# A change to a kernel

A Trainium2 kernel in Tile for eight cores. Each change is traced through the code before it is run; then its result is given, and at the end why.

## The reference

~~~python
import numpy as np
import jax
import jax.numpy as jnp
def _softmax(x, axis=-1):
    return jax.nn.softmax(x, axis=axis)
def _gelu(x):
    return jax.nn.gelu(x, approximate=True)
def _silu(x):
    return jax.nn.silu(x)
def _sigmoid(x):
    return jax.nn.sigmoid(x)
def _layernorm(x, axis=-1, eps=1e-05):
    m = jnp.mean(x, axis=axis, keepdims=True)
    v = jnp.var(x, axis=axis, keepdims=True)
    return (x - m) / jnp.sqrt(v + eps)
def _scatter_add(tgt, idx, src, axis=0):
    return tgt.at[idx].add(src)
def _segment_sum(src, seg, n):
    return jax.ops.segment_sum(src, seg, n)
kernel_name = 'mk_adaln_d1_jaxref_r4_e0b12a'
def setup_float32(seed: int=0):
    np.random.seed(seed)
    _w = jnp.asarray
    def _L0_attn_setup():
        import jax, jax.numpy as jnp
        import numpy as np
        key = jax.random.key(0)
        k1, k2, k3 = jax.random.split(key, 3)
        N, S, D = (8, 512, 256)
        x = jax.random.normal(k1, (N, S, D), dtype=jnp.float32)
        std = np.sqrt(2.0 / D).astype(np.float32)
        w_lhs = jax.random.normal(k2, (1, 1, D), dtype=jnp.float32) * std
        w_rhs = jax.random.normal(k3, (1, 1, D), dtype=jnp.float32) * std
        return {'x': x, 'w_lhs': w_lhs, 'w_rhs': w_rhs}
    _L0_attn_in = _L0_attn_setup()
    def _L0_ffn_setup():
        import jax, jax.numpy as jnp
        import numpy as np
        HIDDEN = 256
        INTER = 1024
        key = jax.random.key(0)
        k1, k2, k3, k4, k5 = jax.random.split(key, 5)
        hidden_states = jax.random.normal(k1, (4, 512, HIDDEN), dtype=jnp.float32)
        W1 = jax.random.normal(k2, (HIDDEN, INTER), dtype=jnp.float32) * (1.0 / np.sqrt(HIDDEN))
        b1 = jax.random.normal(k3, (INTER,), dtype=jnp.float32) * 0.02
        W2 = jax.random.normal(k4, (INTER, HIDDEN), dtype=jnp.float32) * (1.0 / np.sqrt(INTER))
        b2 = jax.random.normal(k5, (HIDDEN,), dtype=jnp.float32) * 0.02
        return {'hidden_states': hidden_states, 'W1': W1, 'b1': b1, 'W2': W2, 'b2': b2}
    _L0_ffn_in = _L0_ffn_setup()
    _L0_c = _w((lambda *s: np.random.randn(*s).astype(np.float32) * 0.05)(8, 256))
    _L0_wmod = _w((lambda *s: np.random.randn(*s).astype(np.float32) * 0.05)(256, 6 * 256) * 256 ** (-0.5))
    _d = {'L0_attn_x': _L0_attn_in['x'], 'L0_attn_w_lhs': _L0_attn_in['w_lhs'], 'L0_attn_w_rhs': _L0_attn_in['w_rhs'], 'L0_ffn_W1': _L0_ffn_in['W1'], 'L0_ffn_b1': _L0_ffn_in['b1'], 'L0_ffn_W2': _L0_ffn_in['W2'], 'L0_ffn_b2': _L0_ffn_in['b2'], 'L0_c': _L0_c, 'L0_wmod': _L0_wmod}
    _x0 = _d['L0_attn_x']
    _d['L0_attn_x'] = jax.random.normal(jax.random.fold_in(jax.random.key(0), 1), (8, 1024, 256), dtype=_x0.dtype)
    del _x0
    return _d
def reference_float32(L0_attn_x, L0_attn_w_lhs, L0_attn_w_rhs, L0_ffn_W1, L0_ffn_b1, L0_ffn_W2, L0_ffn_b2, L0_c, L0_wmod):
    def _L0_attn_ref(x, w_lhs, w_rhs):
        import jax, jax.numpy as jnp
        import numpy as np
        lhs = x * w_lhs
        rhs = x * w_rhs
        scores = jnp.einsum('nsd,ntd->nst', lhs, rhs)
        attn = jax.nn.softmax(scores, axis=2)
        return jnp.einsum('nst,ntd->nsd', attn, x)
    def _L0_ffn_ref(hidden_states, W1, b1, W2, b2):
        import jax, jax.numpy as jnp
        import numpy as np
        HIDDEN = 256
        INTER = 1024
        h = jax.nn.relu(jnp.einsum('bsh,hi->bsi', hidden_states, W1) + b1)
        return jnp.einsum('bsi,ih->bsh', h, W2) + b2
    x = L0_attn_x
    mod = (_silu(L0_c) @ L0_wmod).reshape(L0_c.shape[0], 6, 1, -1)
    sa, ca, ga, sb, cb, gb = (mod[:, 0], mod[:, 1], mod[:, 2], mod[:, 3], mod[:, 4], mod[:, 5])
    ga = (2 * (ga >= 0) - 1) * jnp.maximum(jnp.abs(ga), 0.25)
    gb = (2 * (gb >= 0) - 1) * jnp.maximum(jnp.abs(gb), 0.25)
    h = _layernorm(x, axis=-1) * (1 + ca) + sa
    x = x + ga * _L0_attn_ref(h, L0_attn_w_lhs, L0_attn_w_rhs)
    h = _layernorm(x, axis=-1) * (1 + cb) + sb
    x = x + gb * _L0_ffn_ref(h, L0_ffn_W1, L0_ffn_b1, L0_ffn_W2, L0_ffn_b2)
    return x
_drawn_inputs = setup_float32
def setup_float32(seed=0):
    import zlib
    import numpy as np
    out = dict(_drawn_inputs(seed))
    spreads = {}
    factors = {'L0_attn_w_lhs': 8.0, 'L0_attn_w_rhs': 8.0, 'L0_ffn_b1': 8.0, 'L0_ffn_b2': 8.0}
    for name, (base, spread) in spreads.items():
        noise = np.random.default_rng([zlib.crc32(name.encode()), seed]).standard_normal(out[name].shape)
        drawn = base * np.exp(spread * noise) if base else spread * noise
        out[name] = jnp.asarray(drawn.astype(out[name].dtype))
    for name, factor in factors.items():
        out[name] = (out[name] * factor).astype(out[name].dtype)
    return out
def setup_inputs():
    return {k: jnp.asarray(v).astype(jnp.bfloat16) for k, v in setup_float32(0).items()}
def reference(**inputs):
    out = reference_float32(**{k: v.astype(jnp.float32) for k, v in inputs.items()})
    return jax.tree.map(lambda v: v.astype(jnp.bfloat16), out)
~~~

## The kernel

This version passes the check below. Lines that stand in the diff are not repeated here, as marked.

~~~python
from concourse import bass, mybir
from concourse.libnrt import PhysicalAddress, logical_to_physical_core_id, get_dma_mask_from_physical
from concourse.masks import make_identity
ET = mybir.EngineType
ALU = mybir.AluOpType
ACT = mybir.ActivationFunctionType
AX = mybir.AxisListType
BF = mybir.dt.bfloat16
F32 = mybir.dt.float32
def input_shard_spec():
    return {"L0_attn_x": (("core_a", "core_b", "hbm"), None, None),
            "L0_c": (("core_a", "core_b", "hbm"), None)}
def gather_to_rank0(tc, cc, srcs, slots, ov):
    nc = tc.nc
    for arm in tc.SwitchCoreId(engines=[ET.Pool, ET.SP], n=256):
        base = arm.logical - arm.logical % 8
        r = arm.logical % 8
        node = arm.pa.node_id
        root = PhysicalAddress.from_phys(logical_to_physical_core_id(base, node), node)
        if r == 0:
            cc.wait_entry_barrier(synchronizes=[])
            total = 0
            for q in range(1, 8):
                total += bin(get_dma_mask_from_physical(logical_to_physical_core_id(base + q, node), root.phys)).count("1")
            for j in range(len(srcs)):
                nc.sync.dma_start(out=ov[:, 0, j, :], in_=srcs[j][:])
                cc.wait_inc(cc.sems[j], total, acquire=[slots[j][:]])
                nc.sync.dma_start(out=ov[:, 1:8, j, :], in_=slots[j][:, 1:8, :])
        else:
            mask = get_dma_mask_from_physical(arm.pa.phys, root.phys)
            for j in range(len(srcs)):
                cc.remote_dma(slots[j][:, r, :], srcs[j][:], remote_sem=cc.sems[j],
                              pid=root.pnc, routing_id=root.rid, dma_engine_mask=mask)
def kernel(tc, ins, outs):
# ... lines 35 to 48 stand in the diff
            with tc.manual_schedule(engines={ET.PE, ET.Activation, ET.DVE, ET.Pool, ET.SP}):
                cT = cp.tile([128, 2], BF, name="cT")
# ... lines 51 to 71 stand in the diff
                zero = cp.tile([128, 512], BF, name="zero")
                nc.vector.memset(zero[:], 0.0)
                ident = cp.tile([128, 128], BF, name="ident")
                make_identity(nc, ident[:])
                eps = cp.tile([128, 1], F32, name="eps")
                nc.vector.memset(eps[:], 1e-5)
                one = cp.tile([128, 1], F32, name="one")
# ... lines 79 to 101 stand in the diff
                    nc.scalar.activation(out=rs[q][:], in_=rs[q][:], func=ACT.Exp, scale=-0.5)
                u = cp.tile([128, 2], F32, name="u")
                ua = cp.tile([128, 2], F32, name="ua")
# ... lines 105 to 111 stand in the diff
                nc.scalar.activation(out=th[:], in_=th[:], func=ACT.Exp, scale=-1.0)
                nc.gpsimd.tensor_tensor(out=u[:], in0=wlr[:, 0, :], in1=wlr[:, 1, :], op=ALU.mult)
                nc.gpsimd.tensor_scalar(out=sgn[:], in0=u[:], scalar1=0.0, scalar2=2.0, op0=ALU.is_ge, op1=ALU.mult)
                nc.gpsimd.tensor_tensor(out=sc[:], in0=th[:], in1=cT[:], op=ALU.mult)
# ... lines 116 to 134 stand in the diff
                stats(2, 3)
                rstd(1)
                nc.scalar.activation(out=ua[:], in_=ua[:], func=ACT.Ln)
                nc.scalar.activation(out=ua[:], in_=ua[:], func=ACT.Exp, scale=0.5)
                pm = columns(0)
                normalise(0)
# ... lines 141 to 148 stand in the diff
                nb = [cp.tile([128, 1], F32, name=f"nb{h}") for h in range(2)]
                def transposes(h):
                    pts = [psT.tile([128, 512], BF, name=f"ptx{h}{k}", tag="t") for k in range(2)]
                    for j in range(4):
                        for k in range(2):
                            nc.tensor.transpose(pts[k][:, j * 128:(j + 1) * 128], xn[h * 4 + j][:, k * 128:(k + 1) * 128], ident[:])
# ... lines 155 to 292 stand in the diff
                x2 = [cp.tile([128, 256], BF, name=f"x2{i}") for i in range(NB)]
                s2 = [cp.tile([128, 6], F32, name=f"s2{i}") for i in range(NB)]
                lc = cp.tile([128, NB], F32, name="lc")
                rl = cp.tile([128, NB], F32, name="rl")
                m2 = cp.tile([128, NB, 2], F32, name="m2")
                r2 = cp.tile([128, NB], F32, name="r2")
                po = [None] * NB
                def attend(i):
# ... lines 301 to 307 stand in the diff
                        nc.vector.tensor_scalar(out=lc[:, i:i + 1], in0=po[i][:, 256:257], scalar1=1e-37, scalar2=None, op0=ALU.max)
                    nc.vector.reciprocal(out=rl[:, pair[0]:pair[1] + 1], in_=lc[:, pair[0]:pair[1] + 1])
                    after_sums()
                    for i in pair:
                        nc.vector.scalar_tensor_tensor(out=row256(x1, i), in0=po[i][:, 0:256], scalar=rl[:, i:i + 1], in1=row256(xg, i),
                                                       op0=ALU.mult, op1=ALU.add)
                        if i == pair[0]:
                            after_first()
                    for i in pair:
                        nc.vector.bn_stats(out=s2[i][:], in_=row256(x1, i))
# ... lines 318 to 324 stand in the diff
                    nc.scalar.activation(out=r2[:, sl], in_=r2[:, sl], func=ACT.Exp, scale=-0.5)
                def centre(g):
                    for i in (2 * g, 2 * g + 1):
                        nc.vector.tensor_scalar(out=x2[i][:], in0=row256(x1, i), scalar1=m2[:, i, 0:1], scalar2=r2[:, i:i + 1],
                                                op0=ALU.subtract, op1=ALU.mult)
                def turn(g):
                    p2 = psT.tile([128, 2, 256], BF, name=f"p2{g}", tag="t")
                    for k in range(2):
                        for q in range(2):
# ... lines 334 to 340 stand in the diff
                        ph = psA.tile([128, 256], F32, name=f"ph{g}{n}", tag="a")
                        for k in range(2):
                            nc.tensor.matmul(ph[:], lhsT=w1[:, k, n * 128:(n + 1) * 128], rhs=x2T[:, k, g * 256:(g + 1) * 256], start=(k == 0), stop=(k == 1))
                        if e == "A":
                            nc.scalar.activation(out=hs[g][:, n, :], in_=ph[:], func=ACT.Relu, bias=b1[:, n:n + 1], scale=1.0)
                        else:
                            nc.vector.tensor_scalar(out=hs[g][:, n, :], in0=ph[:], scalar1=b1[:, n:n + 1], scalar2=0.0, op0=ALU.add, op1=ALU.max)
                def ffn2_into(i, pf):
                    g, q = i // 2, i % 2
                    for n in range(8):
                        nc.tensor.matmul(pf[:], lhsT=hs[g][:, n, q * 128:(q + 1) * 128], rhs=w2g[:, n, :], start=(n == 0), stop=(n == 7))
                def finish(i, pf):
                    nc.vector.tensor_tensor(out=res[i][:], in0=pf[:], in1=row256(xb, i), op=ALU.add)
                def ffn2(i):
                    pf = psV.tile([128, 256], F32, name=f"pf{i}", tag="v")
                    ffn2_into(i, pf)
                    finish(i, pf)
                okb = cp.tile([128, NB], BF, name="okb")
                col1 = cp.tile([128, 1], BF, name="col1")
# ... lines 360 to 366 stand in the diff
                    return pk
                def report(pk):
                    with nc.allow_low_precision(reason="a count of at most 1024"):
                        nc.vector.tensor_reduce(out=count[:], in_=pk[:], axis=AX.X, op=ALU.add)
                def true_max():
                    with tc.For_i(0, NB) as i:
                        c128, c256 = bass.ds(i * 128, 128), bass.ds(i * 256, 256)
                        Pr = wp.tile([128, 1024], BF, name="Pr")
                        nm = wp.tile([128, 2], F32, name="nm")
                        ps = []
                        for n in range(2):
                            p_ = psA.tile([128, 512], F32, name=f"M{n}", tag="a")
                            for k in range(2):
                                nc.tensor.matmul(p_[:], lhsT=bT[:, k, c128], rhs=aT[n][:, k, :], start=(k == 0), stop=(k == 1))
                            nc.vector.tensor_reduce(out=nm[:, n:n + 1], in_=p_[:], axis=AX.X, op=ALU.max, negate=True)
                            ps.append(p_)
                        nc.vector.tensor_tensor(out=nm[:, 0:1], in0=nm[:, 0:1], in1=nm[:, 1:2], op=ALU.min)
                        for n in range(2):
                            nc.scalar.activation(out=Pr[:, n * 512:(n + 1) * 512], in_=ps[n][:], func=ACT.Exp, bias=nm[:, 0:1], scale=1.0)
                        pt = psT.tile([128, NB, 128], BF, name="Mt", tag="t")
                        for t in range(NB):
                            nc.tensor.transpose(pt[:, t, :], Pr[:, t * 128:(t + 1) * 128], ident[:])
                        PT = wp.tile([128, NB, 128], BF, name="PT")
# ... lines 390 to 396 stand in the diff
                        nc.vector.scalar_tensor_tensor(out=xq[:], in0=pq[:, 0:256], scalar=rq[:], in1=xg[:, c256], op0=ALU.mult, op1=ALU.add)
                        sq = wp.tile([128, 6], F32, name="sq")
                        nc.vector.bn_stats(out=sq[:], in_=xq[:])
                        mq = wp.tile([128, 2], F32, name="mq")
                        nc.vector.bn_aggr(out=mq[:], in_=sq[:])
                        rr = wp.tile([128, 1], F32, name="rr")
                        nc.scalar.activation(out=rr[:], in_=mq[:, 1:2], func=ACT.Ln, bias=eps[:])
# ... lines 404 to 410 stand in the diff
                        pz = psT.tile([128, 2, 128], BF, name="pz", tag="t")
                        for k in range(2):
# ... lines 413 to 419 stand in the diff
                scales(0)
                attend(2)
                attend(3)
                residual(1)
                scales(1)
                centre(0)
                attend(4)
                attend(5)
                turn(0)
                residual(2)
                scales(2)
                centre(1)
                attend(6)
                attend(7)
                ffn1(0, range(0, 4), "AAAA")
                pk = []
                residual(3, after_sums=lambda: (in_range(), pk.append(tally())), after_first=lambda: report(pk[0]))
                ffn1(0, range(4, 6), "AA")
                turn(1)
                ffn1(0, range(6, 8), "DD")
                scales(3)
                pf01 = [psV.tile([128, 256], F32, name=f"pf{i}", tag="v") for i in range(2)]
                for i in range(2):
                    ffn2_into(i, pf01[i])
                good = nc.values_load(count[0:1, 0:1], min_val=0, max_val=1024)
                with tc.If(good < 1024):
                    true_max()
                    ffn1(0, range(8), "ADADADAD")
                    for i in range(2):
                        ffn2_into(i, pf01[i])
                centre(2)
                finish(0, pf01[0])
                finish(1, pf01[1])
                centre(3)
                turn(2)
                for g in range(1, 4):
                    ffn1(g, range(0, 4), "ADAD")
                    if g == 1:
                        turn(3)
# ... lines 459 to 462 stand in the diff
~~~

## The check

Each version is built for the chip and then run in the instruction-level simulator with its race detector on. The run must end, and the outputs must be finite and agree with the reference within bounds. A version can fail by a data race, a semaphore race, a deadlock, NaN or inf, wrong values, a read of memory that it has not written, or a refusal by the build. The simulator fills memory that was never written with NaN and refuses most reads of bytes that still belong to an earlier tile. Tile gives a tile its slot at its first write; tiles of one tag take their slots in the order in which the code first writes them, while other ready work may be reordered; a deadlock over slots is found when the kernel is built. The race detector takes semaphore waits and drains, with what follows from them, as order. Queue order serves between TensorE's matmuls and transposes, except in the row-tile case below; on another engine it does not order a compute instruction's write after an earlier compute instruction's read, whatever the distance. It also counts as data races, when nothing orders them, two engines on one PSUM bank and 32-partition quadrant, reads included; two matmuls from different row tiles of one tiling mode into one bank and quadrant; and two Pool instructions in which different Q7 cores both read or both write the same 16 partitions, the cores being counted from each operand's start partition. A wait on an engine's compute instruction covers its earlier compute instructions. Most reads of SBUF or PSUM bytes last written under another tensor's name are refused, padding included.

## Change 1, to the kernel above

~~~diff
--- before.py
+++ after.py
@@ -35,14 +35,15 @@
     nc = tc.nc
     x, out = ins["L0_attn_x"], outs[0]
     NB = 8
-    TOP, SHIFT, VSCALE = 84.0, 70.0, 2.0 ** -10
+    TOP, SHIFT, VSCALE = 84.0, 78.0, 2.0 ** -10
     ov = out[:, :, :].rearrange("r (p j) d -> p r j d", j=NB)
     xv = x[0, :, :].rearrange("(p j) d -> p j d", j=NB)
     with tc.sbuf_pool(name="const", bufs=1) as cp, \
             tc.sbuf_pool(name="work", bufs=2) as wp, \
-            tc.psum_pool(name="psA", bufs=4) as psA, \
             tc.psum_pool(name="psV", bufs=2) as psV, \
             tc.psum_pool(name="psT", bufs=2) as psT:
+        psS_scope = tc.psum_pool(name="psS", bufs=2)
+        psS = psS_scope.__enter__()
         slots = [cp.tile([128, 8, 256], BF, name=f"ev{j}") for j in range(NB)]
         res = [cp.tile([128, 256], BF, name=f"res{j}") for j in range(NB)]
         with tc.collective(replica_groups=[list(range(8))], shared_outs=[e[:] for e in slots], sems=NB) as cc:
@@ -51,21 +52,22 @@
                 wlr = cp.tile([128, 2, 2], BF, name="wlr")
                 nc.scalar.dma_start(out=cT[:], in_=ins["L0_c"][0, :].rearrange("(k p) -> p k", p=128))
                 nc.scalar.preload_act_table_set("natural_log_exp_and_others")
-                xa = [cp.tile([128, 4, 256], BF, name=f"xa{h}") for h in range(2)]
+                xa = cp.tile([128, 8, 256], BF, name="xa")
                 wm = [cp.tile([128, 2, 512], BF, name=f"wm{h}") for h in range(3)]
                 wmv = ins["L0_wmod"][:, :].rearrange("(k p) n -> p k n", p=128)
                 w1 = cp.tile([128, 2, 1024], BF, name="w1")
                 w2 = cp.tile([128, 8, 256], BF, name="w2")
                 b1 = cp.tile([128, 8], BF, name="b1")
-                b2r = cp.tile([1, 256], BF, name="b2r")
-                nc.sync.dma_start(out=xa[0][:], in_=xv[:, 0:4, :])
+                b2 = cp.tile([128, 2], BF, name="b2")
+                nc.sync.dma_start(out=xa[:, 0:2, :], in_=xv[:, 0:2, :])
+                nc.sync.dma_start(out=xa[:, 2:4, :], in_=xv[:, 2:4, :])
                 nc.sync.dma_start(out=wlr[:, 0, :], in_=ins["L0_attn_w_lhs"][0, 0, :].rearrange("(k p) -> p k", p=128))
                 nc.sync.dma_start(out=wlr[:, 1, :], in_=ins["L0_attn_w_rhs"][0, 0, :].rearrange("(k p) -> p k", p=128))
                 nc.sync.dma_start(out=wm[0][:], in_=wmv[:, :, 0:512])
-                nc.sync.dma_start(out=xa[1][:], in_=xv[:, 4:8, :])
+                nc.sync.dma_start(out=xa[:, 4:8, :], in_=xv[:, 4:8, :])
                 nc.sync.dma_start(out=wm[1][:], in_=wmv[:, :, 512:1024])
                 nc.sync.dma_start(out=wm[2][:], in_=wmv[:, :, 1024:1536])
-                nc.sync.dma_start(out=b2r[:], in_=ins["L0_ffn_b2"][:].rearrange("(o d) -> o d", o=1))
+                nc.sync.dma_start(out=b2[:], in_=ins["L0_ffn_b2"][:].rearrange("(k p) -> p k", p=128))
                 nc.sync.dma_start(out=w2[:], in_=ins["L0_ffn_W2"][:, :].rearrange("(k p) n -> p k n", p=128))
                 nc.sync.dma_start(out=w1[:], in_=ins["L0_ffn_W1"][:, :].rearrange("(k p) n -> p k n", p=128))
                 nc.sync.dma_start(out=b1[:], in_=ins["L0_ffn_b1"][:].rearrange("(k p) -> p k", p=128))
@@ -79,23 +81,22 @@
                 nc.vector.memset(one[:], 1.0)
                 ones = cp.tile([128, 128], BF, name="ones")
                 nc.gpsimd.memset(ones[:], 1.0)
-                vv = [cp.tile([128, 257], BF, name=f"v{i}") for i in range(NB)]
-                for i in range(NB):
-                    nc.gpsimd.memset(vv[i][:, 256:257], 0.5 * VSCALE)
-                pw = psA.tile([128, 512], F32, name="pw", tag="a")
+                vv = cp.tile([128, NB, 257], BF, name="vv")
+                nc.gpsimd.memset(vv[:, :, 256:257], VSCALE)
+                pw = psS.tile([128, 2, 512], F32, name="pw", tag="a")
                 for n in range(11):
-                    nc.tensor.matmul(pw[:], lhsT=zero[:, 0:128], rhs=zero[:], start=True, stop=True)
+                    nc.tensor.matmul(pw[:, 0, :], lhsT=zero[:, 0:128], rhs=zero[:], start=True, stop=True)
                 st = cp.tile([128, 8, 6], F32, name="st")
                 mv = cp.tile([128, 8, 2], F32, name="mv")
                 rs = [cp.tile([128, 2], F32, name=f"rs{q}") for q in range(4)]
                 xn = [cp.tile([128, 256], BF, name=f"xn{i}") for i in range(NB)]
                 def stats(*blocks):
                     for i in blocks:
-                        nc.vector.bn_stats(out=st[:, i, :], in_=xa[i // 4][:, i % 4, :])
+                        nc.vector.bn_stats(out=st[:, i, :], in_=xa[:, i, :])
                     for i in blocks:
                         nc.vector.bn_aggr(out=mv[:, i, :], in_=st[:, i, :])
                 def normalise(i):
-                    nc.vector.tensor_scalar(out=xn[i][:], in0=xa[i // 4][:, i % 4, :], scalar1=mv[:, i, 0:1],
+                    nc.vector.tensor_scalar(out=xn[i][:], in0=xa[:, i, :], scalar1=mv[:, i, 0:1],
                                             scalar2=rs[i // 2][:, i % 2:i % 2 + 1], op0=ALU.subtract, op1=ALU.mult)
                 def rstd(q):
                     nc.scalar.activation(out=rs[q][:], in_=mv[:, 2 * q:2 * q + 2, 1], func=ACT.Ln, bias=eps[:])
@@ -105,7 +106,6 @@
                 sgn = cp.tile([128, 2], F32, name="sgn")
                 th = cp.tile([128, 2], F32, name="th")
                 sc = cp.tile([128, 2], BF, name="sc")
-                scb = cp.tile([128, 2, 128], BF, name="scb")
                 nc.gpsimd.tensor_scalar(out=th[:], in0=cT[:], scalar1=-80.0, scalar2=None, op0=ALU.max)
                 nc.scalar.activation(out=th[:], in_=th[:], func=ACT.Exp, scale=-1.0)
                 nc.scalar.activation(out=th[:], in_=th[:], func=ACT.Ln, bias=one[:])
@@ -116,19 +116,13 @@
                 nc.gpsimd.tensor_scalar(out=sgn[:], in0=sgn[:], scalar1=1.0, scalar2=None, op0=ALU.subtract)
                 nc.gpsimd.tensor_tensor(out=ua[:], in0=u[:], in1=sgn[:], op=ALU.mult)
                 nc.gpsimd.tensor_scalar(out=ua[:], in0=ua[:], scalar1=1e-37, scalar2=None, op0=ALU.max)
-                for k in range(2):
-                    nc.gpsimd.tensor_copy(out=scb[:, k, :], in_=sc[:, k:k + 1].to_broadcast([128, 128]))
-                modT = cp.tile([128, 4, 2], F32, name="modT")
-                def columns(half):
-                    base = half * 3
-                    pm = psV.tile([128, 4], F32, name=f"pm{half}", tag="v")
-                    for v in range(2):
-                        for h in range(2):
-                            col = v * 2 + h
-                            off = (base + v) * 256 + h * 128
-                            for k in range(2):
-                                nc.tensor.matmul(pm[:, col:col + 1], lhsT=wm[off // 512][:, k, off % 512:off % 512 + 128],
-                                                 rhs=sc[:, k:k + 1], start=(k == 0), stop=(k == 1))
+                mod = cp.tile([128, 6, 2], F32, name="mod")
+                def columns(h):
+                    pm = psV.tile([128, 4], F32, name=f"pm{h}", tag="v")
+                    for col in range(4):
+                        for k in range(2):
+                            nc.tensor.matmul(pm[:, col:col + 1], lhsT=wm[h][:, k, col * 128:(col + 1) * 128],
+                                             rhs=sc[:, k:k + 1], start=(k == 0), stop=(k == 1))
                     return pm
                 stats(0, 1)
                 rstd(0)
@@ -141,8 +135,9 @@
                 normalise(1)
                 normalise(2)
                 normalise(3)
-                nc.vector.tensor_tensor(out=modT[:, 0, :], in0=pm[:, 0:2], in1=ua[:], op=ALU.mult)
-                nc.vector.scalar_tensor_tensor(out=modT[:, 1, :], in0=pm[:, 2:4], scalar=1.0, in1=ua[:], op0=ALU.add, op1=ALU.mult)
+                ab = cp.tile([128, 2, 2], F32, name="ab")
+                nc.vector.tensor_tensor(out=ab[:, 0, :], in0=pm[:, 0:2], in1=ua[:], op=ALU.mult)
+                nc.vector.scalar_tensor_tensor(out=ab[:, 1, :], in0=pm[:, 2:4], scalar=1.0, in1=ua[:], op0=ALU.add, op1=ALU.mult)
                 aT = [cp.tile([128, 2, 512], BF, name=f"aT{h}") for h in range(2)]
                 bT = cp.tile([128, 2, 1024], BF, name="bT")
                 sq = [cp.tile([128, 2, 512], BF, name=f"sq{h}") for h in range(2)]
@@ -155,138 +150,133 @@
                     return pts
                 def fill_a(h, k, pts, engine):
                     if engine == "A":
-                        nc.scalar.activation(out=aT[h][:, k, :], in_=pts[k][:], func=ACT.Identity, bias=modT[:, 0, k:k + 1], scale=modT[:, 1, k:k + 1])
+                        nc.scalar.activation(out=aT[h][:, k, :], in_=pts[k][:], func=ACT.Identity, bias=ab[:, 0, k:k + 1], scale=ab[:, 1, k:k + 1])
                     else:
-                        nc.vector.tensor_scalar(out=aT[h][:, k, :], in0=pts[k][:], scalar1=modT[:, 1, k:k + 1], scalar2=modT[:, 0, k:k + 1],
+                        nc.vector.tensor_scalar(out=aT[h][:, k, :], in0=pts[k][:], scalar1=ab[:, 1, k:k + 1], scalar2=ab[:, 0, k:k + 1],
                                                 op0=ALU.mult, op1=ALU.add)
                 def fill_b(h, k):
                     nc.vector.tensor_scalar(out=bT[:, k, h * 512:(h + 1) * 512], in0=aT[h][:, k, :], scalar1=sgn[:, k:k + 1], scalar2=None, op0=ALU.mult)
                 def norms(h):
-                    pn = psT.tile([128, 512], F32, name=f"pn{h}", tag="t")
+                    pn = psV.tile([128, 512], F32, name=f"pn{h}", tag="v")
                     for k in range(2):
                         nc.tensor.matmul(pn[:], lhsT=ones[:], rhs=sq[h][:, k, :], start=(k == 0), stop=(k == 1))
                     return pn
                 def largest(h, pn):
                     nc.vector.tensor_reduce(out=nb[h][:], in_=pn[:], axis=AX.X, op=ALU.max, negate=True)
-                P = [cp.tile([128, 1024], BF, name=f"P{i}") for i in range(NB)]
-                S = {}
-                def scores(i, n):
-                    ps = psA.tile([128, 512], F32, name=f"S{i}{n}", tag="a")
+                P = cp.tile([128, NB, 1024], BF, name="P")
+                def scores(ps, half, i, n):
                     for k in (1, 0):
-                        nc.tensor.matmul(ps[:], lhsT=bT[:, k, i * 128:(i + 1) * 128],
-                                         rhs=aT[n][:, k, :], start=(k == 1), stop=(k == 0))
-                    S[i, n] = ps
-                def exponent(i, n, shift):
-                    nc.scalar.activation(out=P[i][:, n * 512:(n + 1) * 512], in_=S[i, n][:], func=ACT.Exp, bias=shift[:], scale=1.0)
+                        nc.tensor.matmul(ps[:, half, :], lhsT=bT[:, k, i * 128:(i + 1) * 128], rhs=aT[n][:, k, :],
+                                         start=(k == 1), stop=(k == 0))
+                def pair_scores(i, n):
+                    ps = psS.tile([128, 2, 512], F32, name=f"S{i}{n}", tag="a")
+                    for q in range(2):
+                        scores(ps, q, i + q, n)
+                    return ps
+                def pair_exponent(i, n, ps, shift):
+                    nc.scalar.activation(out=P[:, i:i + 2, n * 512:(n + 1) * 512], in_=ps[:], func=ACT.Exp, bias=shift[:], scale=1.0)
+                def whole_row(i, shift):
+                    ps = psS.tile([128, 2, 512], F32, name=f"S{i}", tag="a")
+                    for n in range(2):
+                        scores(ps, n, i, n)
+                    nc.scalar.activation(out=P[:, i, :], in_=ps[:].rearrange("p a b -> p (a b)"), func=ACT.Exp, bias=shift[:], scale=1.0)
                 pts = transposes(0)
                 fill_a(0, 0, pts, "A")
                 fill_a(0, 1, pts, "D")
                 fill_b(0, 1)
                 fill_b(0, 0)
                 nc.gpsimd.tensor_tensor(out=sq[0][:], in0=aT[0][:], in1=aT[0][:], op=ALU.mult)
-                for i in range(4):
-                    scores(i, 0)
+                s00 = pair_scores(0, 0)
+                s20 = pair_scores(2, 0)
                 junk = cp.tile([128, 256], F32, name="junk")
                 nm7 = cp.tile([128, 1], F32, name="nm7")
-                nr7 = cp.tile([128, 1], F32, name="nr7")
-                r7 = rs[3][:, 1:2]
-                x7 = xa[1][:, 3, :]
                 stats(4, 5)
-                nc.scalar.activation(out=junk[:], in_=x7, func=ACT.Copy, scale=-1.0 / 256, accum_out=nm7[:])
-                nc.scalar.activation(out=junk[:], in_=x7, func=ACT.Square, bias=nm7[:], accum_out=nr7[:])
+                nc.scalar.activation(out=junk[:], in_=xa[:, 7, :], func=ACT.Copy, scale=-1.0 / 4096, accum_out=nm7[:])
+                nc.scalar.activation(out=junk[:], in_=xa[:, 7, :], func=ACT.Square, scale=1.0 / 16, bias=nm7[:], accum_out=mv[:, 7, 1:2])
+                nc.vector.tensor_copy(out=mod[:, 0:2, :].rearrange("p a b -> p (a b)"), in_=pm[:])
                 rstd(2)
                 stats(6)
-                nc.scalar.activation(out=r7, in_=nr7[:], func=ACT.Ln, bias=eps[:], scale=1.0 / 256)
-                nc.scalar.activation(out=r7, in_=r7, func=ACT.Exp, scale=-0.5)
-                nc.scalar.activation(out=rs[3][:, 0:1], in_=mv[:, 6, 1:2], func=ACT.Ln, bias=eps[:])
-                nc.scalar.activation(out=rs[3][:, 0:1], in_=rs[3][:, 0:1], func=ACT.Exp, scale=-0.5)
-                nc.scalar.activation(out=nr7[:], in_=nm7[:], func=ACT.Copy, scale=r7)
-                nc.scalar.activation(out=xn[7][:], in_=x7, func=ACT.Identity, scale=r7, bias=nr7[:])
-                for i in (4, 5, 6):
+                nc.vector.tensor_scalar(out=mv[:, 7, 0:1], in0=nm7[:], scalar1=-16.0, scalar2=None, op0=ALU.mult)
+                rstd(3)
+                for i in (4, 5):
                     normalise(i)
                 pn = norms(0)
+                for i in (6, 7):
+                    normalise(i)
                 largest(0, pn)
                 nC0 = cp.tile([128, 1], F32, name="nC0")
                 nc.vector.tensor_scalar(out=nC0[:], in0=nb[0][:], scalar1=TOP, scalar2=-SHIFT, op0=ALU.add, op1=ALU.min)
-                for i in range(4):
-                    exponent(i, 0, nC0)
-                prs = []
-                def row(h):
-                    pr = psV.tile([128, 512], F32, name=f"pr{h}", tag="v")
-                    for k in range(2):
-                        nc.tensor.matmul(pr[:], lhsT=scb[:, k, :], rhs=wm[h][:, k, :], start=(k == 0), stop=(k == 1))
-                    prs.append(pr)
-                row(0)
+                pair_exponent(0, 0, s00, nC0)
+                pm = columns(1)
+                nc.vector.tensor_copy(out=mod[:, 2:4, :].rearrange("p a b -> p (a b)"), in_=pm[:])
                 pts = transposes(1)
-                row(1)
                 fill_a(1, 1, pts, "D")
-                fill_a(1, 0, pts, "D")
-                nc.vector.tensor_tensor(out=sq[1][:], in0=aT[1][:], in1=aT[1][:], op=ALU.mult)
-                scores(0, 1)
-                scores(1, 1)
+                fill_a(1, 0, pts, "A")
+                nc.vector.tensor_tensor(out=sq[1][:, 1, :], in0=aT[1][:, 1, :], in1=aT[1][:, 1, :], op=ALU.mult)
+                nc.scalar.activation(out=sq[1][:, 0, :], in_=aT[1][:, 0, :], func=ACT.Square)
+                pair_exponent(2, 0, s20, nC0)
+                pm = columns(2)
+                nc.vector.tensor_copy(out=mod[:, 4:6, :].rearrange("p a b -> p (a b)"), in_=pm[:])
+                s01 = pair_scores(0, 1)
                 pn = norms(1)
+                largest(1, pn)
+                nC1 = cp.tile([128, 1], F32, name="nC1")
+                okC = cp.tile([128, 1], F32, name="okC")
+                nc.vector.tensor_scalar(out=nC1[:], in0=nb[1][:], scalar1=TOP, scalar2=nC0[:], op0=ALU.add, op1=ALU.min)
                 fill_b(1, 1)
                 fill_b(1, 0)
-                largest(1, pn)
-                nC1 = cp.tile([128, 1], F32, name="nC1")
-                nc.vector.tensor_scalar(out=nC1[:], in0=nb[1][:], scalar1=TOP, scalar2=nC0[:], op0=ALU.add, op1=ALU.min)
-                nC0b = cp.tile([128, 1], F32, name="nC0b")
-                okC = cp.tile([128, 1], F32, name="okC")
-                nc.vector.tensor_scalar(out=nC0b[:], in0=nb[1][:], scalar1=nb[0][:], scalar2=0.5, op0=ALU.add, op1=ALU.mult)
-                nc.vector.tensor_scalar(out=nC0b[:], in0=nC0b[:], scalar1=TOP, scalar2=nC0[:], op0=ALU.add, op1=ALU.min)
-                nc.vector.tensor_tensor(out=okC[:], in0=nC0b[:], in1=nC0[:], op=ALU.is_equal)
-                def gate(src, name):
-                    mag = cp.tile([128, 256], F32, name=name + "m")
-                    nc.vector.tensor_scalar(out=mag[:], in0=src, scalar1=-1.0, scalar2=None, op0=ALU.mult)
-                    sg_ = cp.tile([128, 256], F32, name=name + "s")
-                    nc.vector.tensor_scalar(out=sg_[:], in0=src, scalar1=0.0, scalar2=0.5, op0=ALU.is_ge, op1=ALU.subtract)
-                    nc.vector.tensor_tensor(out=mag[:], in0=mag[:], in1=src, op=ALU.max)
-                    g = cp.tile([128, 256], F32, name=name)
-                    nc.vector.scalar_tensor_tensor(out=g[:], in0=mag[:], scalar=0.25, in1=sg_[:], op0=ALU.max, op1=ALU.mult)
-                    return g
-                exponent(0, 1, nC1)
-                exponent(1, 1, nC1)
-                scores(2, 1)
-                exponent(2, 1, nC1)
-                ga = gate(prs[1][:, 0:256], "ga")
-                gs = cp.tile([128, 256], F32, name="gs")
-                nc.vector.scalar_tensor_tensor(out=gs[:], in0=prs[0][:, 0:256], scalar=2.0, in1=ga[:], op0=ALU.mult, op1=ALU.mult)
-                g1 = cp.tile([128, 256], BF, name="g1")
-                nc.vector.scalar_tensor_tensor(out=g1[:], in0=prs[0][:, 256:512], scalar=1.0, in1=ga[:], op0=ALU.add, op1=ALU.mult)
-                nc.vector.tensor_scalar(out=g1[:], in0=g1[:], scalar1=VSCALE, scalar2=None, op0=ALU.mult)
+                nc.vector.tensor_tensor(out=okC[:], in0=nC1[:], in1=nC0[:], op=ALU.is_equal)
+                gt = cp.tile([128, 2, 2], F32, name="gt")
+                sg_ = cp.tile([128, 2, 2], F32, name="sg_")
+                g_ = mod[:, 2:6:3, :]
+                nc.gpsimd.tensor_scalar(out=sg_[:], in0=g_, scalar1=0.0, scalar2=2.0, op0=ALU.is_ge, op1=ALU.mult)
+                nc.gpsimd.tensor_scalar(out=sg_[:], in0=sg_[:], scalar1=1.0, scalar2=None, op0=ALU.subtract)
+                nc.gpsimd.tensor_tensor(out=gt[:], in0=sg_[:], in1=g_, op=ALU.mult)
+                nc.gpsimd.tensor_scalar(out=gt[:], in0=gt[:], scalar1=0.25, scalar2=None, op0=ALU.max)
+                nc.gpsimd.tensor_scalar(out=mod[:, 1:5:3, :], in0=mod[:, 1:5:3, :], scalar1=1.0, scalar2=None, op0=ALU.add)
+                nc.gpsimd.tensor_tensor(out=gt[:], in0=gt[:], in1=sg_[:], op=ALU.mult)
+                cols = cp.tile([128, 4, 2], F32, name="cols")
+                nc.gpsimd.tensor_tensor(out=cols[:, 0, :], in0=mod[:, 1, :], in1=gt[:, 0, :], op=ALU.mult)
+                nc.gpsimd.tensor_tensor(out=cols[:, 1, :], in0=mod[:, 0, :], in1=gt[:, 0, :], op=ALU.mult)
+                nc.gpsimd.tensor_scalar(out=cols[:, 0, :], in0=cols[:, 0, :], scalar1=VSCALE, scalar2=None, op0=ALU.mult)
+                dg = [cp.tile([128, 2, 2, 128], BF, name=f"dg{h}") for h in range(2)]
+                sp = [cp.tile([128, 2, 256], BF, name=f"sp{h}") for h in range(2)]
+                def diagonal(h):
+                    for v in range(2):
+                        for k in range(2):
+                            nc.gpsimd.tensor_scalar(out=dg[h][:, v, k, :], in0=ident[:], scalar1=cols[:, 2 * h + v, k:k + 1], scalar2=None, op0=ALU.mult)
+                def spread(h):
+                    pg = psV.tile([128, 512], F32, name=f"pg{h}", tag="v")
+                    nc.tensor.matmul(pg[:], lhsT=ones[:], rhs=dg[h][:].rearrange("p a b c -> p (a b c)"), start=True, stop=True)
+                    nc.vector.tensor_copy(out=sp[h][:].rearrange("p a b -> p (a b)"), in_=pg[:])
+                diagonal(0)
+                s21 = pair_scores(2, 1)
+                pair_exponent(0, 1, s01, nC1)
+                pair_exponent(2, 1, s21, nC1)
+                whole_row(4, nC1)
+                spread(0)
                 for i in range(NB):
-                    nc.vector.tensor_tensor(out=vv[i][:, 0:256], in0=xn[i][:], in1=g1[:], op=ALU.mult)
+                    nc.vector.tensor_tensor(out=vv[:, i, 0:256], in0=xn[i][:], in1=sp[0][:, 0, :], op=ALU.mult)
                 xg = cp.tile([128, NB * 256], F32, name="xg")
                 def row256(t, i):
                     return t[:, i * 256:(i + 1) * 256]
-                for i in range(NB):
-                    nc.gpsimd.tensor_tensor(out=row256(xg, i), in0=xa[i // 4][:, i % 4, :], in1=gs[:], op=ALU.add)
-                scores(3, 1)
-                exponent(3, 1, nC1)
-                for i in range(4, 6):
-                    for n, shift in ((0, nC0b), (1, nC1)):
-                        scores(i, n)
-                        exponent(i, n, shift)
-                row(2)
-                pm = columns(1)
-                gb = gate(prs[2][:, 256:512], "gb")
-                gbh = cp.tile([128, 256], BF, name="gbh")
-                nc.vector.tensor_scalar(out=gbh[:], in0=gb[:], scalar1=2.0, scalar2=None, op0=ALU.mult)
-                nc.vector.tensor_copy(out=modT[:, 2, :], in_=pm[:, 0:2])
-                nc.vector.tensor_scalar(out=modT[:, 3, :], in0=pm[:, 2:4], scalar1=1.0, scalar2=None, op0=ALU.add)
-                for n, shift in ((0, nC0b), (1, nC1)):
-                    scores(6, n)
-                    exponent(6, n, shift)
-                pb = psV.tile([128, 256], F32, name="pb", tag="v")
-                nc.tensor.matmul(pb[:], lhsT=ones[0:1, :], rhs=b2r[:], start=True, stop=True)
-                for n, shift in ((0, nC0b), (1, nC1)):
-                    scores(7, n)
-                    exponent(7, n, shift)
-                gb2 = cp.tile([128, 256], F32, name="gb2")
-                nc.vector.scalar_tensor_tensor(out=gb2[:], in0=pb[:], scalar=2.0, in1=gb[:], op0=ALU.mult, op1=ALU.mult)
+                for i in range(2):
+                    nc.gpsimd.tensor_tensor(out=row256(xg, i), in0=xa[:, i, :], in1=sp[0][:, 1, :], op=ALU.add)
+                nc.gpsimd.tensor_copy(out=cols[:, 2, :], in_=gt[:, 1, :])
+                nc.gpsimd.tensor_tensor(out=cols[:, 3, :], in0=b2[:], in1=gt[:, 1, :], op=ALU.mult)
+                diagonal(1)
+                for i in range(2, NB):
+                    nc.gpsimd.tensor_tensor(out=row256(xg, i), in0=xa[:, i, :], in1=sp[0][:, 1, :], op=ALU.add)
+                whole_row(5, nC1)
+                whole_row(6, nC1)
+                spread(1)
+                whole_row(7, nC1)
                 w2g = cp.tile([128, 8, 256], BF, name="w2g")
                 for k in range(8):
-                    nc.gpsimd.tensor_tensor(out=w2g[:, k, :], in0=w2[:, k, :], in1=gbh[:], op=ALU.mult)
+                    nc.gpsimd.tensor_tensor(out=w2g[:, k, :], in0=w2[:, k, :], in1=sp[1][:, 0, :], op=ALU.mult)
+                psS_scope.__exit__(None, None, None)
+                psA_scope = tc.psum_pool(name="psA", bufs=4)
+                psA = psA_scope.__enter__()
                 x2T = cp.tile([128, 2, 1024], BF, name="x2T")
                 x1 = cp.tile([128, NB * 256], F32, name="x1")
                 xb = cp.tile([128, NB * 256], F32, name="xb")
@@ -301,7 +291,7 @@
                     pool, tag = (psA, "a") if 2 <= i < 6 else (psV, "v")
                     po[i] = pool.tile([128, 257], F32, name=f"po{i}", tag=tag)
                     for t in range(8):
-                        nc.tensor.matmul(po[i][:], lhsT=P[t][:, i * 128:(i + 1) * 128], rhs=vv[t][:], start=(t == 0), stop=(t == 7))
+                        nc.tensor.matmul(po[i][:], lhsT=P[:, t, i * 128:(i + 1) * 128], rhs=vv[:, t, :], start=(t == 0), stop=(t == 7))
                 def residual(g, after_sums=lambda: None, after_first=lambda: None):
                     pair = (2 * g, 2 * g + 1)
                     for i in pair:
@@ -318,7 +308,7 @@
                     for i in pair:
                         nc.vector.bn_aggr(out=m2[:, i, :], in_=s2[i][:])
                     for i in pair:
-                        nc.gpsimd.tensor_tensor(out=row256(xb, i), in0=row256(x1, i), in1=gb2[:], op=ALU.add)
+                        nc.gpsimd.tensor_tensor(out=row256(xb, i), in0=row256(x1, i), in1=sp[1][:, 1, :], op=ALU.add)
                 def scales(g):
                     sl = slice(2 * g, 2 * g + 2)
                     nc.scalar.activation(out=r2[:, sl], in_=m2[:, sl, 1], func=ACT.Ln, bias=eps[:])
@@ -334,7 +324,7 @@
                             nc.tensor.transpose(p2[:, k, q * 128:(q + 1) * 128], x2[2 * g + q][:, k * 128:(k + 1) * 128], ident[:])
                     for k in range(2):
                         nc.scalar.activation(out=x2T[:, k, g * 256:(g + 1) * 256], in_=p2[:, k, :], func=ACT.Identity,
-                                             bias=modT[:, 2, k:k + 1], scale=modT[:, 3, k:k + 1])
+                                             bias=mod[:, 3, k:k + 1], scale=mod[:, 4, k:k + 1])
                 hs = [cp.tile([128, 8, 256], BF, name=f"hs{g}") for g in range(4)]
                 def ffn1(g, chunks, engines):
                     for n, e in zip(chunks, engines):
@@ -360,7 +350,7 @@
                 nc.gpsimd.memset(col1[:], 1.0)
                 count = cp.tile([1, 1], mybir.dt.int32, name="count")
                 def in_range():
-                    nc.vector.tensor_scalar(out=okb[:], in0=lc[:], scalar1=0.5e-32 * VSCALE, scalar2=okC[:], op0=ALU.is_ge, op1=ALU.mult)
+                    nc.vector.tensor_scalar(out=okb[:], in0=lc[:], scalar1=1e-32 * VSCALE, scalar2=okC[:], op0=ALU.is_ge, op1=ALU.mult)
                 def tally():
                     pk = psT.tile([1, NB], F32, name="pk", tag="t")
                     nc.tensor.matmul(pk[:], lhsT=col1[:], rhs=okb[:], start=True, stop=True)
@@ -390,7 +380,7 @@
                         nc.vector.tensor_copy(out=PT[:], in_=pt[:])
                         pq = psA.tile([128, 257], F32, name="pq", tag="a")
                         for t in range(NB):
-                            nc.tensor.matmul(pq[:], lhsT=PT[:, t, :], rhs=vv[t][:], start=(t == 0), stop=(t == 7))
+                            nc.tensor.matmul(pq[:], lhsT=PT[:, t, :], rhs=vv[:, t, :], start=(t == 0), stop=(t == 7))
                         rq = wp.tile([128, 1], F32, name="rq")
                         nc.vector.reciprocal(out=rq[:], in_=pq[:, 256:257])
                         xq = wp.tile([128, 256], F32, name="xq")
@@ -404,7 +394,7 @@
                         nc.scalar.activation(out=rr[:], in_=rr[:], func=ACT.Exp, scale=-0.5)
                         yq = wp.tile([128, 256], BF, name="yq")
                         nc.vector.tensor_scalar(out=yq[:], in0=xq[:], scalar1=mq[:, 0:1], scalar2=rr[:], op0=ALU.subtract, op1=ALU.mult)
-                        nc.vector.tensor_tensor(out=xb[:, c256], in0=xq[:], in1=gb2[:], op=ALU.add)
+                        nc.vector.tensor_tensor(out=xb[:, c256], in0=xq[:], in1=sp[1][:, 1, :], op=ALU.add)
                         nc.vector.tensor_copy(out=x1[:, c256], in_=xq[:])
                         nc.vector.tensor_copy(out=m2[:, bass.ds(i, 1), :].rearrange("p a b -> p (a b)"), in_=mq[:])
                         nc.vector.tensor_copy(out=r2[:, bass.ds(i, 1)], in_=rr[:])
@@ -413,7 +403,7 @@
                             nc.tensor.transpose(pz[:, k, :], yq[:, k * 128:(k + 1) * 128], ident[:])
                         for k in range(2):
                             nc.scalar.activation(out=x2T[:, k, c128], in_=pz[:, k, :], func=ACT.Identity,
-                                                 bias=modT[:, 2, k:k + 1], scale=modT[:, 3, k:k + 1])
+                                                 bias=mod[:, 3, k:k + 1], scale=mod[:, 4, k:k + 1])
                 attend(0)
                 attend(1)
                 residual(0)
@@ -459,4 +449,5 @@
                     ffn1(g, range(4, 8), "ADAD")
                     ffn2(2 * g)
                     ffn2(2 * g + 1)
+            psA_scope.__exit__(None, None, None)
             gather_to_rank0(tc, cc, res, slots, ov)
~~~

### Trace

1. The hunks, in order.
   - SHIFT goes from 70 to 78. `psA` leaves the `with`, and `psS` (2 bufs, tag "a") is entered by hand.
   - `xa` becomes one tile filled by three DMAs. `b2` [128, 2] replaces `b2r`.
   - `vv` becomes one tile with a count column of VSCALE. `pw` becomes [128, 2, 512].
   - `scb` goes. `modT` becomes `mod` [128, 6, 2], and `columns(h)` covers all of `wm[h]`. `ab` is new.
   - `norms` moves from `psT` to `psV`. `P` becomes one tile. Scores are taken by pair or by whole row.
   - Block 7's statistics go through `mv`. `nC0b` goes.
   - The gates move to Pool, with `gt`, `cols`, `dg` and `sp`.
   - `psS` exits, and `psA` (4 bufs) opens before `attend` and exits at the end.
   - `residual`, `turn` and `true_max` take `sp[1]` and `mod`. The `in_range` threshold doubles.

2. PSUM space. A `psS` tile is 2*512*4 = 4096 bytes, two banks, and two slots make 4 banks. With `psV` 2 and `psT` 2 that is 8 of 8. After `psS_scope.__exit__`, `psA` takes 4 one-bank slots, again 8. `psS` is entered last and left first, and `psA` likewise, so the nesting holds. Each matmul writes `ps[:, half, :]`, 512 fp32, one bank, as the Trainium skill's PSUM page requires.

3. Could the "a" slots lock up? First writes: pw slot 0, S00 slot 1, S20 slot 0 (pw has no reader), S01 slot 1 after the exp of S00, S21 slot 0 after the exp of S20, S4 slot 1, S5 slot 0, S6 slot 1, S7 slot 0. ACT runs exp(0,0), the fill and Square of half 1, exp(2,0), exp(0,1), exp(2,1), then rows 4 to 7. The exp of S00 needs `nC0`, from `norms(0)`, which PE issues before S01. The exp of S01 needs `nC1`, from `norms(1)`, which PE issues before S21. S4 waits for exp(0,1), whose inputs are all earlier in PE order. No cycle.

4. Could the "v" slots lock up? The order begins pm0, pn0, pm1, pm2, pn1, pg0, pg1, po0, po1. pm1 takes pm0's slot after `nc.vector.tensor_copy(out=mod[:, 0:2, :]...)`, which precedes `largest(0, pn)` on DVE and needs only `columns(0)`. pm2 follows `largest(0)`, and pn1 follows the copy of pm1. pg0 needs `diagonal(0)` on Pool, which needs all of `mod`. pg1 needs `diagonal(1)`, behind two `xg` rows that need only `sp[0]`. The chain PE, DVE, Pool, PE always moves forward.

5. Are the modulation indices right? `columns(0)` gives wm[0] columns 0 to 511: sa k=0,1 and ca k=0,1, so `mod` 0 and 1. `columns(1)` gives ga and sb (2, 3); `columns(2)` gives cb and gb (4, 5). `2:6:3` selects 2 and 5, both gates. `1:5:3` selects 1 and 4, both scales, and adds one. `turn` uses bias `mod[:, 3]` (sb) and scale `mod[:, 4]` (1+cb). `ab` adds its own one and reads `pm`, not `mod`, so nothing is added twice. Each column's `start` clears the bank's bits only after the previous column's k=1 has accumulated, which suits the PSUM page.

6. Gate values. `sg_` is 2*(g>=0)-1. `gt` is |g|, then max 0.25, then signed. That is the full gate, where the earlier version carried half with a count column of 0.5*VSCALE, so VSCALE and the doubled threshold agree. `cols` 0 is (1+ca)*ga*VSCALE, 1 is sa*ga, 2 is gb, 3 is b2*gb. `ones.T @ dg` sums one nonzero per column, so column v*256+k*128+c holds `cols[2h+v]` at partition c, half k, which is feature k*128+c. The bf16 rounding in `sp` is about 0.4 % of small terms.

7. Block 7. Copy with scale -1/4096 accumulates -mean/16. Square of x/16 - mean/16 sums to the variance, written to `mv[:, 7, 1:2]`. DVE writes `mv[:, 7, 0:1]` as -16*nm7, the mean. `rstd(3)` reads `mv[:, 6:8, 1]` after `stats(6)` and Square, and `normalise(7)` reads both. All bytes are written first, under their own names.

8. Does one shift per query still hold? Query half 0 uses `nC0` for key blocks 0 to 3 and `nC1` for 4 to 7; half 1 uses `nC1` throughout. `okC` tests `nC1 == nC0`, and a mismatch sends the count to 0 and the run into `true_max`. Norms: |u| averages about 0.32, so a norm is about 81, spread 11, maximum near 120. nb+84 is about -36, so both shifts are -78. The exponent stays at or below 84 in every case.

9. Does SHIFT 78 starve the sums? The threshold 1e-32 is e^-73.7, so a row's largest score must pass about 4.3. Scores spread by about 8 over 1024 keys, so row maxima lie near 20 or more: e^-58, far above bf16's smallest normal. A row that failed would take the fallback.

10. New operands. Pool reads only SBUF, `mod`, `b2`, `ident`, `cols`, `xa`, `sp` and `w2` among the tiles read. PSUM is read by ACT and DVE only, each bank by one engine per tile. The ACT read of [128, 2, 512] is 1024 elements, under the Trainium skill's ScalarE limit of 4K for PSUM, with an output of equal shape. Odd `vv` rows start on 514-byte steps, which are element-aligned. Every Pool operand starts at partition 0, so the cores keep their partitions.

11. Could `psA` overwrite live `psS` banks? `po2` may land where S6 or S7 stood, while ACT reads them. The S tiles are Tile tiles with tracked readers, and their release depends on all accessors, so `po2` waits for those exps. Readers of `psA` tiles read only what their own matmuls wrote. SBUF shrinks on balance: `scb` and the F32 gate tiles outweigh `dg` and `sp`.

12. Forecast: a pass. The riskiest access is the reuse of `psS` banks by `psA` within the schedule, closed by the releases tied to the accessors of each S tile. Next is the single shift `nC1` for blocks 4 to 7, closed by the `okC` line and the fallback.

Verdict before the run: it passes the check (chance of passing: 82 in 100).

### Result

The version passed the check.

## Why change 1 passed

A near version gave wrong values:

~~~text
AssertionError: relative error 1.892074e-01 > 2e-2
assert 0.18920739661376418 < 0.02
~~~

From that version to this one (the hunks that bear on the fault; 9 others are left out):

~~~diff
--- before.py
+++ after.py
@@ -82,6 +83,6 @@
                 nc.gpsimd.memset(ones[:], 1.0)
                 vv = cp.tile([128, NB, 257], BF, name="vv")
-                nc.gpsimd.memset(vv[:, :, 256:257], 0.5 * VSCALE)
-                pw = psA.tile([128, 2, 512], F32, name="pw", tag="a")
+                nc.gpsimd.memset(vv[:, :, 256:257], VSCALE)
+                pw = psS.tile([128, 2, 512], F32, name="pw", tag="a")
                 for n in range(11):
                     nc.tensor.matmul(pw[:, 0, :], lhsT=zero[:, 0:128], rhs=zero[:], start=True, stop=True)
~~~

The change could most easily have broken in the attention's scale. The kernel before it carried half a gate: `gate` multiplies by `is_ge` minus 0.5, so `g1` holds half of (1+ca)·ga·VSCALE, and the count column `0.5 * VSCALE` makes up for it. The change builds the full signed gate in `gt` (`scalar1=0.0, scalar2=2.0`, then minus 1.0), so `sp[0]` and the values in `vv` are full size.

`residual` forms `po[i][:, 0:256]` times the reciprocal of `po[i][:, 256:257]`. The column must therefore weigh VSCALE, and `nc.gpsimd.memset(vv[:, :, 256:257], VSCALE)` makes it so.

The near version shares the full gates but kept `0.5 * VSCALE`. Its divisor was half the true sum, so the part of the attention term that `vv` carries came out doubled (the sa·ga part goes through `xg`), finite and without a race: hence `relative error 1.892074e-01 > 2e-2`. `true_max` divides by the same column, so the fallback would not have hidden it. The message names no line; this cause follows from the code's arithmetic, which also gives the deciding rule: numerator and count column must carry the same factor.

The rest of the passing version also holds: `psS` and later `psA` each fit 8 banks with `psV` and `psT`, and a mismatch of `nC1` and `nC0` zeroes `okC`.

On a chip. No chip run of this version is shown, and a pass in the simulator leaves that open.

The trace in hindsight. The forecast was right. Step 6 decided it: it matched the full gate to a count column of VSCALE, the very match that the near version lacked.

Step 4, "needs all of `mod`": `diagonal(0)` depends on rows 0, 1, 2, 4 and 5; row 3 is never read on Pool, though all three copies are needed. In the same step the `xg` rows "need only `sp[0]`" is false: they also read `xa[:, i, :]`.

Step 10, "each bank by one engine per tile": in `true_max` both DVE's `tensor_reduce` and ACT's Exp read each M tile; Exp takes `nm`, so it follows the reductions.

Steps 8 and 9 estimate norms and row maxima; these were not run separately. Step 9's "must pass about 4.3" is too strict: the threshold tests a row's whole sum over 1024 keys, so the largest score alone may lie lower. The result settles the slot doubts of steps 3, 4 and 11 for the build and simulator only.

To carry over. When a change moves a constant factor in the gate that scales attention values, check that the column that sums the softmax weights, and any fallback dividing by it, carries the same factor.
